# A change to a kernel

A Trainium2 kernel in raw Bass. Each change is traced through the code before it is run; then its result is given, and at the end why.

## The kernel

This version passes the check below. Parts that the changes do not touch are left out, as marked.

~~~python
from contextlib import ExitStack
import concourse.bass as bass
from concourse import mybir
F32 = mybir.dt.float32
F16 = mybir.dt.float16
ALU = mybir.AluOpType
ACT = mybir.ActivationFunctionType
AX_X = mybir.AxisListType.X
P = 128
D = 128
KC = 77
NH = 16
HD = D // NH
VSCALE = 1 / 8
FD = 2 * HD
HQ = 4
QW = HQ * KC
EPS = 1e-5
QC = 8
QG = P // QC
KT = KC + P - QC
QB = 2 * HD
Q_STEP = QC * QB * NH + NH
Q_PITCH = QC * Q_STEP
NE = 8
GB = 4
GT = GB * P
# ... lines 28 to 34 stand in the diff
def wait(eng, sem, value):
    if isinstance(value, int) and value <= 0:
        return
    eng.wait_ge(sem, value)
def inside(n, lo, hi):
    return lo <= n < hi if isinstance(n, int) else True
def slots(eng, first, lo, hi, last, body):
    for n in range(first, lo):
        body(n, n % 2)
    if hi > lo:
# ... lines 45 to 51 left out
def layernorm_constants(nc, name, stats, mean, rstd, B):
    with ExitStack() as ctx:
        def sb(n, w):
            return ctx.enter_context(nc.sbuf_tensor(f"{name}_{n}", [P, w], F32))
        diff, var, sd, newton = sb("diff", B), sb("var", B), sb("sd", B), sb("newton", B)
        step = ctx.enter_context(nc.semaphore(f"{name}_step"))
        root = ctx.enter_context(nc.semaphore(f"{name}_root"))
        with nc.Block(name=name) as block:
            @block.scalar
            def _(act):
                act.wait_ge(step, 6)
                nc.scalar.activation(sd[:, :], var[:, :], ACT.Sqrt).then_inc(root, 1)
            @block.vector
            def _(dve):
                done = 0
                def link(ins):
                    nonlocal done
                    done += 1
                    ins.then_inc(step, 1)
                    dve.wait_ge(step, done)
# ... lines 72 to 87 left out
def load_x(nc, B, x, x_all, stats):
    G = 4
    with ExitStack() as ctx:
        loaded = [ctx.enter_context(nc.semaphore(f"x_loaded{g}")) for g in range(G)]
        with nc.Block(name="load") as block:
            @block.sync
            def _(sp):
                for g in range(G):
                    own = slice(g * B // G, (g + 1) * B // G)
                    sp.dma_start(x_all[:, own, :], x[:, own, :]).then_inc(loaded[g], 16)
            @block.vector
            def _(dve):
                for g in range(G):
                    dve.wait_ge(loaded[g], 16)
                    for n in range(g * B // G, (g + 1) * B // G):
                        nc.vector.bn_stats(stats[:, n, :], x_all[:, n, :])
def feature_attention(nc, B, io, x_all, stats, mean, rstd, ident, gates):
    with ExitStack() as ctx:
        def sb(n, s, d=F32):
            return ctx.enter_context(nc.sbuf_tensor("a0_" + n, s, d))
        def parts(n, s):
# ... lines 109 to 116 stand in the diff
        head_mask = sb("head_mask", [P, 8])
        fc_w, fc_b = sb("fc_w", [P, 2, D]), sb("fc_b", [P, D])
        xn = [sb(f"xn{p}", [P, D]) for p in range(2)]
        xc = [sb(f"xc{p}", [P, P + KC]) for p in range(2)]
        feat = [sb(f"feat{p}", [P, 2, P + KC]) for p in range(2)]
        kfeat = [sb(f"kfeat{p}", [P, 2, 8, KC]) for p in range(2)]
        vfeat = [parts(f"vfeat{p}", [KC, NH, FD + 1]) for p in range(2)]
        mixed = [sb(f"mixed{p}", [P, NH, FD]) for p in range(2)]
        mixed_t = [sb(f"mixed_t{p}", [P, 2, P]) for p in range(2)]
        top, shift = ([sb(f"{n}{k}", [P, HQ]) for k in range(4)] for n in ("top", "shift"))
# ... lines 127 to 142 left out
        y_ready, x_biased, x_ready = sem("y_ready"), sem("x_biased"), sem("x_ready")
        SCALE = float(D) ** -0.5
# ... lines 145 to 148 left out
        with nc.Block(name="a0") as block:
            @block.sync
            def _(sp):
                for t, src in WEIGHTS:
                    sp.dma_start(t[:, :], src).then_inc(weights_in, 16)
                sp.dma_start(fc_w[:, :, :], io["fc_w"]).then_inc(weights_in, 16)
                def slot(n, p):
                    if inside(n, 0, B):
                        wait(sp, z_ready, n - 1)
                        sp.dma_start(xc[p][:, P:P + KC], io["ctx"][:, n, :]).then_inc(ctx_in[p], 16)
                slots(sp, 0, LO, HI, B, slot)
            @block.tensor
            def _(pe):
                def prep_turn(n, p):
                    if inside(n, 0, B):
# ... lines 164 to 166 left out
                        nc.tensor.transpose(prep_ps[:, 0:P], xn[p][:, :], ident[:, :]).then_inc(xn_t, 1)
                def prep_z(n, p):
                    if inside(n, 0, B):
# ... lines 170 to 173 left out
                        for c in range(2):
                            mm = nc.tensor.matmul(prep_ps[:, 256 * c:256 * c + P + KC], fm_w[:, c, :], xc[p][:, :],
                                                  start=True, stop=True)
                        mm.then_inc(z_ready, 1)
                def prep_value(n, p):
                    if inside(n, 0, B):
                        pe.wait_ge(feat_ready, min(n + 2, B) if isinstance(n, int) else n + 2)
# ... lines 181 to 183 left out
                        mm.then_inc(value_t, 1)
# ... lines 185 to 326 left out
            def _(dve):
# ... lines 328 to 347 left out
                def shift_by_max(n, u):
                    if inside(n, 0, B):
                        dve.wait_ge(top_ready, 4 * n + u + 1)
                        if u in ON_DVE:
                            wait(dve, prob_ready, 4 * n + u - 3)
                            nc.vector.tensor_tensor(
                                prob[u][:, :, :], score_ps[u % 2][:, 0:QW].rearrange("q (h k) -> q h k", h=HQ),
                                top[u][:, :].unsqueeze(2).broadcast_to([P, HQ, KC]), ALU.subtract).then_inc(shift_ready, 1)
# ... lines 356 to 359 left out
                def low_prob(n, u):
                    if inside(n, 0, B):
                        dve.wait_ge(prob_high, 4 * n + u + 1)
                        own = [t[:, :, :].rearrange("k h q -> k (h q)") for t in prob_t[u]]
                        nc.vector.tensor_tensor(own[1], trans_ps[u % 2][0:KC, :], own[0],
                                                ALU.subtract).then_inc(prob_low, 1)
                def low_value(n, p):
                    if inside(n, 0, B):
                        dve.wait_ge(value_high, n + 1)
                        v = prep_ps[0:KC, 0:NH * FD].rearrange("k (h f) -> k h f", h=NH)
                        nc.vector.scalar_tensor_tensor(out=vfeat[p][1][:, :, 0:FD], in0=v, scalar=VSCALE,
                                                       in1=vfeat[p][0][:, :, 0:FD], op0=ALU.mult,
                                                       op1=ALU.subtract).then_inc(value_low, 1)
# ... lines 373 to 385 left out
                def residual(n):
                    if inside(n, 0, B):
                        dve.wait_ge(y_ready, n + 1)
                        dve.wait_ge(x_biased, n + 1)
                        nc.vector.tensor_tensor(x_all[:, n, :], x_all[:, n, :], fin_ps[:, 0:D],
                                                ALU.add).then_inc(x_ready, 1)
                def statistics(n):
                    if inside(n, 0, B):
                        dve.wait_ge(x_ready, n + 1)
                        nc.vector.bn_stats(stats[:, n, :], x_all[:, n, :])
                def slot(n, p):
# ... lines 397 to 404 left out
                    shift_by_max(n, 1)
                    low_prob(n - 1, 3)
                    low_value(n, p)
                    row_max(n, 2)
                    statistics(n - 3)
                    shift_by_max(n, 2)
                    low_prob(n, 0)
                    row_max(n, 3)
                    normalize(n + 3, o)
# ... lines 414 to 419 stand in the diff
        high_ready = ctx.enter_context(nc.semaphore(f"{name}_high_ready"))
        stage = [ctx.enter_context(nc.sbuf_tensor(f"{name}_stage{k}", list(high.shape), F32))
                 for k, (_, high, _, _) in enumerate(parts)]
        with nc.Block(name=name) as block:
            @block.sync
            def _(sp):
                for k, (t, (src, _, _, _)) in enumerate(zip(stage, parts)):
                    sp.dma_start(t[:, :, :], src).then_inc(loaded[k], 16)
            @block.scalar
            def _(act):
                for k, (t, (_, high, _, scale)) in enumerate(zip(stage, parts)):
                    act.wait_ge(loaded[k], 16)
                    nc.scalar.activation(high, t[:, :, :], ACT.Copy, scale=scale).then_inc(high_ready, 1)
            @block.vector
            def _(dve):
                for k, (t, (_, high, low, scale)) in enumerate(zip(stage, parts)):
                    dve.wait_ge(high_ready, k + 1)
                    flat = [v.rearrange("p a b -> p (a b)") for v in (t[:, :, :], high, low)]
                    nc.vector.scalar_tensor_tensor(out=flat[2], in0=flat[0], scalar=scale, in1=flat[1],
                                                   op0=ALU.mult, op1=ALU.subtract)
def router(nc, name, B, io, x_all, mean, rstd, ident, x_high, x_low, logits, weights, actor=None):
    G = B // GB
    with ExitStack() as ctx:
        def sb(n, s):
            return ctx.enter_context(nc.sbuf_tensor(f"{name}_{n}", s, F32))
        def ps(n):
            return [ctx.enter_context(nc.psum_tensor(f"{name}_{n}{p}", [P, GT], F32)) for p in range(2)]
        def sem(n):
            return ctx.enter_context(nc.semaphore(f"{name}_{n}"))
# ... lines 449 to 451 left out
        turn_ps, logit_ps = ps("turn_ps"), ps("logit_ps")
        weights_in = sem("weights_in")
        xn_ready, turned, xt_ready = sem("xn_ready"), sem("turned"), sem("xt_ready")
        high_ready, low_ready = sem("high_ready"), sem("low_ready")
# ... lines 456 to 458 left out
        pieces = [[t[:, :, :].rearrange("p a b -> p (a b)").rearrange("p (g w) -> p g w", g=G) for t in (t32, high, low)]
# ... lines 460 to 462 left out
        if actor:
# ... lines 464 to 467 left out
            hidden = [sb(f"hidden{p}", [AH, GT]) for p in range(2)]
# ... lines 469 to 472 left out
            tanh_ready, hidden_ready = sem("tanh_ready"), sem("hidden_ready")
            actor_ready, actor_copied = sem("actor_ready"), sem("actor_copied")
        with nc.Block(name=name) as block:
            @block.sync
            def _(sp):
                for t, src in loads:
                    sp.dma_start(t[:, :], src).then_inc(weights_in, 16)
                for t, arrived, (src, _, _) in zip(stage, stage_in, weights):
                    sp.dma_start(t[:, :, :], src).then_inc(arrived, 16)
# ... lines 482 to 546 left out
            def _(pe):
# ... lines 548 to 563 left out
                def route(g, p):
                    if inside(g, 0, G):
# ... lines 566 to 570 left out
                        mm.then_inc(logits_ready, 1)
                def actor_out(g, p):
                    if actor and inside(g, 0, G):
                        pe.wait_ge(hidden_ready, g + 1)
                        wait(pe, actor_copied, g - 1)
                        for t in range(GB):
                            mm = nc.tensor.matmul(actor_ps[p][:, MAX_K * t:MAX_K * (t + 1)],
                                                  hidden[p][:, P * t:P * (t + 1)], w2[:, :], start=True, stop=True)
                        mm.then_inc(actor_ready, 1)
# ... lines 580 to 587 left out
            def _(act):
                act.wait_ge(weights_in, 16 * len(loads))
                def copy_xn(g, p):
                    if inside(g, 0, G):
                        act.wait_ge(turned, g + 1)
                        wait(act, low_ready, g - 1)
                        wait(act, logits_ready, g - 1)
                        nc.scalar.activation(xt[p][:, :], turn_ps[p][:, :], ACT.Copy).then_inc(xt_ready, 1)
                def pre_activation(g, p):
                    if actor and inside(g, 0, G):
                        act.wait_ge(pre_ps_ready, g + 1)
                        wait(act, hidden_ready, g - 1)
                        nc.scalar.activation(pre[p][:, :], hidden_ps[p][0:AH, :], ACT.Identity,
                                             bias=b1[:, 0:1]).then_inc(pre_ready, 1)
                def tanh(g, p):
                    if actor and inside(g, 0, G):
                        act.wait_ge(cube_ready, g + 1)
                        nc.scalar.activation(cube[p][:, :], cube[p][:, :], ACT.Tanh,
                                             scale=(2.0 / 3.141592653589793) ** 0.5).then_inc(tanh_ready, 1)
                def high_weights(g):
                    if inside(g, 0, G):
                        for arrived, (t32, high, _) in zip(stage_in, pieces):
                            act.wait_ge(arrived, 16)
                            last = nc.scalar.activation(high[:, g, :], t32[:, g, :], ACT.Copy, scale=WSCALE)
                        last.then_inc(weights_high, 1)
# ... lines 613 to 620 left out
            def _(pool):
                def low_part(g, p):
                    if inside(g, 0, G):
                        pool.wait_ge(high_ready, g + 1)
                        nc.gpsimd.tensor_tensor(x_low[:, g, :], xt[p][:, :], x_high[:, g, :],
                                                ALU.subtract).then_inc(low_ready, 1)
                def cubed(g, p):
                    if actor and inside(g, 0, G):
                        pool.wait_ge(factor_ready, g + 1)
                        nc.gpsimd.tensor_tensor(cube[p][:, :], cube[p][:, :], pre[p][:, :],
                                                ALU.mult).then_inc(cube_ready, 1)
                def slot(g, p):
# ... lines 633 to 639 stand in the diff
        probs, rank, cmp_ = sb("probs", [P, B, NE]), sb("rank", [P, B, NE]), sb("cmp", [P, B, NE])
# ... lines 641 to 646 stand in the diff
        def wide(t, n=NE):
            return t[:, :].unsqueeze(2).broadcast_to([P, B, n])
        with nc.Block(name=name) as block:
            @block.sync
            def _(sp):
# ... lines 652 to 661 stand in the diff
                def link(ins):
                    nonlocal done
                    done += 1
                    ins.then_inc(step, 1)
                    dve.wait_ge(step, done)
                l3 = logits[:, :, :].rearrange("q g (t e) -> q (g t) e", e=NE)
                link(nc.vector.tensor_reduce(one[:, :], l3, AX_X, ALU.max))
                link(nc.vector.tensor_tensor(probs[:, :, :], l3, wide(one), ALU.subtract))
                dve.wait_ge(consts_in, 32)
                if actor is not None:
# ... lines 672 to 684 left out
                link(nc.vector.tensor_copy(rank[:, :, :], after[:, :].unsqueeze(1).broadcast_to([P, B, NE])))
                for d in range(1, NE):
                    ge, front, back = cmp_[:, :, 0:NE - d], slice(0, NE - d), slice(d, NE)
                    link(nc.vector.tensor_tensor(ge, probs[:, :, front], probs[:, :, back], ALU.is_ge))
                    link(nc.vector.tensor_tensor(rank[:, :, front], rank[:, :, front], ge, ALU.subtract))
                    link(nc.vector.tensor_tensor(rank[:, :, back], rank[:, :, back], ge, ALU.add))
                link(nc.vector.tensor_tensor(rank[:, :, :], rank[:, :, :], wide(allowed), ALU.is_lt))
                link(nc.vector.tensor_tensor(probs[:, :, :], probs[:, :, :], rank[:, :, :], ALU.mult))
                if actor is None:
                    link(nc.vector.tensor_reduce(total[:, :], probs[:, :, :], AX_X, ALU.add))
# ... lines 695 to 702 stand in the diff
        def sb(n, s, d=F32):
            return [ctx.enter_context(nc.sbuf_tensor(f"{name}_{n}{k}", s, d)) for k in range(RING)]
        def ps(n, k):
            return [ctx.enter_context(nc.psum_tensor(f"{name}_{n}{p}", [P, GT], F32)) for p in range(k)]
        def sem(n):
            return ctx.enter_context(nc.semaphore(f"{name}_{n}"))
        act_out, hidden = sb("act_out", [rows, GT]), sb("hidden", [rows, GT])
        high, low = sb("high", [rows, GT], F16), sb("low", [rows, GT], F16)
        in_ps = [ps(f"in{k}_", banks) for k in range(len(w_in))]
        y_ps = ps("y", 2)
        in_ready, act_ready, hidden_ready = sem("in_ready"), sem("act_ready"), sem("hidden_ready")
        high_ready, low_ready, down_done = sem("high_ready"), sem("low_ready"), sem("down_done")
        x_ready = sem("x_ready")
# ... lines 716 to 718 left out
        def groups(eng, body):
            body(0)
            with eng.Fori(1, G) as g:
                body(g)
        def late(g, m, by, body):
            if m >= by:
                body(g, m - by)
            elif not isinstance(g, int) or g > 0:
                body(g - 1, m - by + M)
        with nc.Block(name=name) as block:
            @block.tensor
            def _(pe):
                def project(g, m):
                    for k, (wh, wl) in enumerate(w_in):
                        if k == 0:
                            wait(pe, hidden_ready, M * g + m + 1 - banks)
                        dst, own = in_ps[k][m % banks][0:rows, :], slice(rows * m, rows * (m + 1))
                        nc.tensor.matmul(dst, wh[:, 0, own], x_high[:, g, :], start=True, stop=False)
                        nc.tensor.matmul(dst, wl[:, 0, own], x_high[:, g, :], start=False, stop=False)
                        mm = nc.tensor.matmul(dst, wh[:, 0, own], x_low[:, g, :], start=False, stop=True)
                    mm.then_inc(in_ready, 1)
                def down(g, m):
                    e, c = m // per, m % per
                    pe.wait_ge(low_ready, M * g + m + 1)
                    if c == 0:
                        wait(pe, x_ready, NE * g + e - 1)
                    for t in range(GB):
                        own, dst = slice(P * t, P * (t + 1)), y_ps[e % 2][:, D * t:D * (t + 1)]
                        parts = [(high, 0), (high, 1), (low, 0)]
                        for k, (h, part) in enumerate(parts):
                            mm = nc.tensor.matmul(dst, h[m % RING][:, own], w_down[part][:, m, :],
                                                  start=(c == 0 and t == 0 and k == 0), stop=(c == per - 1 and k == 2),
                                                  skip_group_check=True)
                    mm.then_inc(down_done, 1)
                def group(g):
                    for m in range(M):
                        project(g, m)
                        late(g, m, lag, down)
                groups(pe, group)
                for m in range(M - lag, M):
                    down(G - 1, m)
            @block.scalar
            def _(act):
                def split(g, m):
                    act.wait_ge(hidden_ready, M * g + m + 1)
                    wait(act, down_done, M * g + m + 1 - RING)
                    nc.scalar.activation(high[m % RING][:, :], hidden[m % RING][:, :], ACT.Copy).then_inc(high_ready, 1)
                def group(g):
                    for m in range(M):
                        act.wait_ge(in_ready, M * g + m + 1)
                        wait(act, hidden_ready, M * g + m + 1 - RING)
                        func, scale = (ACT.Silu, 1.0 / WSCALE) if gated else (ACT.Relu, 1.0 / WSCALE ** 2)
                        nc.scalar.activation(act_out[m % RING][:, :], in_ps[0][m % banks][0:rows, :], func,
                                             scale=scale).then_inc(act_ready, 1)
                        late(g, m, 1, split)
                groups(act, group)
                split(G - 1, M - 1)
            @block.vector
            def _(dve):
                def accumulate(g, e):
                    dve.wait_ge(down_done, M * g + per * (e + 1))
                    for t in range(GB):
                        n = GB * g + t
                        wait(dve, x_ready, NE * g + e)
                        last = nc.vector.scalar_tensor_tensor(
                            out=x_all[:, n, :], in0=y_ps[e % 2][:, D * t:D * (t + 1)], scalar=scores[:, n, e, :],
                            in1=x_all[:, n, :], op0=ALU.mult, op1=ALU.add)
                    last.then_inc(x_ready, 1)
                    if e == NE - 1 and stats is not None:
                        dve.wait_ge(x_ready, NE * (g + 1))
                        for t in range(GB):
                            n = GB * g + t
                            nc.vector.bn_stats(stats[:, n, :], x_all[:, n, :])
                def finish(g, m):
                    if m % per == per - 1:
                        accumulate(g, m // per)
                def group(g):
                    for m in range(M):
                        k = m % RING
                        dve.wait_ge(act_ready, M * g + m + 1)
                        wait(dve, low_ready, M * g + m + 1 - RING)
                        dst, a = hidden[k][:, :], act_out[k][:, :]
                        src = in_ps[-1][m % banks][0:rows, :]
                        scalar, op = (1.0 / WSCALE, ALU.mult) if gated else (0.0, ALU.max)
                        nc.vector.scalar_tensor_tensor(out=dst, in0=src, scalar=scalar, in1=a, op0=op,
                                                       op1=ALU.mult).then_inc(hidden_ready, 1)
                        late(g, m, lag + 1, finish)
                groups(dve, group)
                for m in range(M - lag - 1, M):
                    finish(G - 1, m)
            @block.gpsimd
            def _(pool):
                def group(g):
                    for m in range(M):
                        k = m % RING
                        pool.wait_ge(high_ready, M * g + m + 1)
                        nc.gpsimd.tensor_tensor(low[k][:, :], hidden[k][:, :], high[k][:, :],
                                                ALU.subtract).then_inc(low_ready, 1)
                groups(pool, group)
            if out is not None:
                @block.sync
                def _(sp):
                    def group(g):
                        sp.wait_ge(x_ready, NE * (g + 1))
                        sp.dma_start(by_group[0][:, g, :], by_group[1][:, g, :]).then_inc(x_stored, 16)
                    by_group = [t.rearrange("q (g t) d -> q g (t d)", t=GB) for t in (out, x_all[:, :, :])]
                    groups(sp, group)
                    sp.wait_ge(x_stored, 16 * G)
def relative_attention(nc, B, io, x_all, stats, mean, rstd, ident, gates, q_dram, r_dram):
    with ExitStack() as ctx:
        def sb(n, s, d=F32):
            return ctx.enter_context(nc.sbuf_tensor("a1_" + n, s, d))
        def parts(n, s):
            return [sb(f"{n}_{k}", s, F16) for k in ("high", "low")]
        def ps(n):
            return ctx.enter_context(nc.psum_tensor("a1_" + n, [P, 512], F32))
        def sem(n):
            return ctx.enter_context(nc.semaphore("a1_" + n))
# ... lines 837 to 869 left out
        Q_COLS, K_COLS, V_COLS, ROW_COLS = slice(0, P), slice(P, P + KC), slice(256, 256 + D), slice(384, 384 + D)
# ... lines 871 to 877 left out
        cleared, q_zeroed = sem("cleared"), sem("q_zeroed")
# ... lines 879 to 882 left out
        rows_ready, rows_high, rows_low, q_head_ready = (sem(n) for n in ("rows", "rows_high", "rows_low", "q_head"))
# ... lines 884 to 890 left out
        y_ready, x_biased, x_ready = sem("y_ready"), sem("x_biased"), sem("x_ready")
        SCALE = float(HD) ** -0.5
# ... lines 893 to 898 left out
        with nc.Block(name="a1") as block:
# ... lines 900 to 1152 left out
            def _(dve):
# ... lines 1154 to 1247 left out
                def add_relative(n, p):
                    if inside(n, 0, B):
                        dve.wait_ge(rel_divided, n + 1)
                        dve.wait_ge(divided, n + 1)
                        nc.vector.tensor_tensor(mixed[p][:, :, :], mixed[p][:, :, :], rel[p][:, :, :],
                                                ALU.add).then_inc(mixed_ready, 1)
                def residual(n):
                    if inside(n, 0, B):
                        dve.wait_ge(y_ready, n + 1)
                        dve.wait_ge(x_biased, n + 1)
                        nc.vector.tensor_tensor(x_all[:, n, :], x_all[:, n, :], fin_ps[:, 0:D],
                                                ALU.add).then_inc(x_ready, 1)
                def statistics(n):
                    if inside(n, 0, B):
                        dve.wait_ge(x_ready, n + 1)
                        nc.vector.bn_stats(stats[:, n, :], x_all[:, n, :])
# ... lines 1264 to 1290 left out
def flamingo_kernel(nc, io, out):
    B = io["x"].shape[1]
    with ExitStack() as ctx:
        def sb(n, s):
            return ctx.enter_context(nc.sbuf_tensor(n, s, F32))
        x_all = sb("x_all", [P, B, D])
        stats, mean, rstd = sb("stats", [P, B, 6]), sb("mean", [P, B, 1]), sb("rstd", [P, B, 1])
        ident, gates = sb("ident", [P, P]), sb("gates", [P, 4])
        consts_in = ctx.enter_context(nc.semaphore("consts_in"))
        gates_ready = ctx.enter_context(nc.semaphore("gates_ready"))
        with nc.Block(name="consts") as block:
            @block.scalar
            def _(act):
                act.dma_start(ident[:, :], io["ident"]).then_inc(consts_in, 16)
                act.dma_start(gates[:, :], io["gates"]).then_inc(consts_in, 16)
                act.wait_ge(consts_in, 32)
                nc.scalar.activation(gates[:, :], gates[:, :], ACT.Tanh).then_inc(gates_ready, 1)
        load_x(nc, B, io["x"], x_all, stats)
        layernorm_constants(nc, "ln0", stats, mean[:, :, 0], rstd[:, :, 0], B)
        feature_attention(nc, B, io, x_all, stats, mean, rstd, ident, gates)
        layernorm_constants(nc, "ln1", stats, mean[:, :, 0], rstd[:, :, 0], B)
        x_high = ctx.enter_context(nc.sbuf_tensor("x_high", [P, B // GB, GT], F16))
        x_low = ctx.enter_context(nc.sbuf_tensor("x_low", [P, B // GB, GT], F16))
        logits, scores = sb("logits", [P, B // GB, GB * NE]), sb("scores", [P, B, NE, 1])
        with ExitStack() as layer:
            def parts(n, s):
# ... lines 1317 to 1327 stand in the diff
        relative_attention(nc, B, io, x_all, stats, mean, rstd, ident, gates, q_dram, r_dram)
        layernorm_constants(nc, "ln3", stats, mean[:, :, 0], rstd[:, :, 0], B)
        with ExitStack() as layer:
            def parts(n, s):
                return [layer.enter_context(nc.sbuf_tensor(f"{n}_{k}", s, F16)) for k in ("high", "low")]
            w1, w2 = parts("w1", [P, 1, NE * I1]), parts("w2", [R1, NE * C1, D])
            router(nc, "r1", B, io, x_all, mean, rstd, ident, x_high, x_low, logits,
                   [(io["w1"], *w1), (io["w2"], *w2)])
            expert_scores(nc, "e1", B, io, logits, None, scores, gates[:, 3:4])
            experts(nc, "f1", B, x_high, x_low, x_all, scores, [w1], w2, R1, C1, 4, 4, out=out)
def _layout(np, a):
    B = a["x"].shape[0]
# ... lines 1340 to 1344 left out
    d["gates"] = tile(np.stack([a["g_xattn"][0], a["g_ffn"][0], a["g_xattn"][1], a["g_ffn"][1]])[None, :], (P, 1))
# ... lines 1346 to 1348 left out
    d["fm_sign"] = np.stack([head, -1.0 * head], axis=2).reshape(P, 2 * NH).astype(np.float32)
    d["fm_b"] = tile(a["L0_xattn_fm_b"], NH)[:, None]
    d["row_sign"] = np.where(row % FD < HD, 1.0, -1.0).astype(np.float32)[:, None]
    d["head_mask"] = (row[:, None] // FD == np.arange(8)[None, :]).astype(np.float32)
    d["fc_w"] = a["L0_xattn_fc_w"].T.reshape(2, P, D).transpose(1, 0, 2)
    d["fc_b"] = tile(a["L0_xattn_fc_b"][None, :], (P, 1))
    d["r0_router"] = a["L0_ffn_router_w"].T
    d["actor_w1"] = a["L0_ffn_actor_w1"].T
    d["actor_b1"] = a["L0_ffn_actor_b1"][:, None]
    d["actor_w2"] = a["L0_ffn_actor_w2"].T
# ... lines 1359 to 1367 stand in the diff
    for n in "qkvo":
        d[f"w_{n}"] = a[f"L1_xattn_W{n}"]
    d["b_q"], d["b_k"] = a["L1_xattn_bq"][:, None], a["L1_xattn_bk"][:, None]
    by_d = np.arange(D).reshape(NH, HD).T.reshape(D)
    d["w_rows"] = a["L1_xattn_Wq"][:, by_d]
    d["b_rows"] = tile(a["L1_xattn_bq"][by_d][None, :], (P, 1))
    d["high_rows"] = (row % QB < HD).astype(np.float32)[:, None]
    d["b_v"] = tile(a["L1_xattn_bv"][:, None], (1, P))
    d["b_o"] = tile(a["L1_xattn_bo"][None, :], (P, 1))
    d["head_mask16"] = head.astype(np.float32)
# ... lines 1378 to 1383 left out
def kernel(**inputs):
# ... lines 1385 to 1389 left out
    io = {k: nc.dram_tensor(f"in_{k}", v.shape, mybir.dt.from_np(v.dtype), kind="ExternalInput").ap()
# ... lines 1391 to 1395 left out
~~~

## The check

Each version is built for the chip and then run in the instruction-level simulator with its race detector on. The run must end, and the outputs must be finite and agree with the reference within bounds. A version can fail by a data race, a semaphore race, a deadlock, NaN or inf, wrong values, a read of memory that it has not written, or a refusal by the build. The simulator fills memory that was never written with NaN and refuses most reads of bytes that still belong to an earlier tile.

## Change 1, to the kernel above

~~~diff
--- before.py
+++ after.py
@@ -28,7 +28,12 @@
 AH = 50
 MAX_K = 6
 TOP_K = 2
-I0, R0, C0 = 336, 112, 3
+I0 = 336
+M0 = NE * I0 // P
+FULL = NE * (I0 // P)
+HALF = P // 2
+REST = I0 % P - HALF
+TILES = NE + NE // 2 + 1
 I1, R1, C1 = 256, 128, 2
 WSCALE = 256.0
 RING = 8
@@ -109,8 +114,10 @@
             return [sb(f"{n}_{k}", s, F16) for k in ("high", "low")]
         def ps(n):
             return ctx.enter_context(nc.psum_tensor("a0_" + n, [P, 512], F32))
+        own_semaphores = []
         def sem(n):
-            return ctx.enter_context(nc.semaphore("a0_" + n))
+            own_semaphores.append(nc.alloc_semaphore("a0_" + n))
+            return own_semaphores[-1]
         w_rep, w_sign = sb("w_rep", [P, HD]), sb("w_sign", [P, 2 * 8 * 2])
         fm_w = sb("fm_w", [P, 2, P])
         b_rep, b_sign, fm_b = sb("b_rep", [P, 1]), sb("b_sign", [P, 1]), sb("fm_b", [P, 1])
@@ -414,6 +421,7 @@
                     shift_by_max(n, 3)
                     low_prob(n, 1)
                 slots(dve, -3, LO, HI, LAST, slot)
+        nc.clear_and_free_semaphores(own_semaphores)
 def split_float16(nc, name, parts):
     with ExitStack() as ctx:
         loaded = [ctx.enter_context(nc.semaphore(f"{name}_loaded{k}")) for k in range(len(parts))]
@@ -633,7 +641,7 @@
                     low_part(g + 1, 1 - p)
                     cubed(g, p)
                 slots(pool, -1, LO, HI, LAST, slot)
-def expert_scores(nc, name, B, io, logits, actor, scores, gate):
+def expert_scores(nc, name, B, io, logits, actor, scores, gate, ident=None, s_dram=None):
     with ExitStack() as ctx:
         def sb(n, s):
             return ctx.enter_context(nc.sbuf_tensor(f"{name}_{n}", s, F32))
@@ -641,6 +649,11 @@
         one, total = sb("one", [P, B]), sb("total", [P, B])
         after = sb("after", [P, NE])
         first, allowed, best = sb("first", [P, MAX_K]), sb("allowed", [P, B]), sb("best", [P, B])
+        if s_dram is not None:
+            by_expert, turned = sb("by_expert", [P, NE, B]), sb("turned", [P, NE * B])
+            turn_ps = ctx.enter_context(nc.psum_tensor(f"{name}_turn_ps", [P, NE * B], F32))
+            scores_ready, turn_ready, turn_copied, stored = (ctx.enter_context(nc.semaphore(f"{name}_{n}"))
+                                                             for n in ("scores_ready", "turn", "copied", "stored"))
         consts_in = ctx.enter_context(nc.semaphore(f"{name}_consts_in"))
         step = ctx.enter_context(nc.semaphore(f"{name}_step"))
         exped = ctx.enter_context(nc.semaphore(f"{name}_exped"))
@@ -652,10 +665,26 @@
                 sp.dma_start(after[:, :], io["experts_after"]).then_inc(consts_in, 16)
                 sp.dma_start(first[:, :], io["first_k"]).then_inc(consts_in, 16)
                 sp.wait_ge(consts_in, 32)
+                if s_dram is not None:
+                    sp.wait_ge(turn_copied, 1)
+                    rows = s_dram.rearrange("e (n t) -> (e n) t", t=P).rearrange("(c r) t -> r c t", r=P)
+                    sp.dma_start(rows, turned[:, :].rearrange("r (c t) -> r c t", t=P)).then_inc(stored, 16)
+                    sp.wait_ge(stored, 16)
             @block.scalar
             def _(act):
                 act.wait_ge(step, 2)
                 nc.scalar.activation(probs[:, :, :], probs[:, :, :], ACT.Exp).then_inc(exped, 1)
+                if s_dram is not None:
+                    act.wait_ge(turn_ready, 1)
+                    nc.scalar.activation(turned[:, :], turn_ps[:, :], ACT.Copy).then_inc(turn_copied, 1)
+            if s_dram is not None:
+                @block.tensor
+                def _(pe):
+                    pe.wait_ge(scores_ready, 1)
+                    flat = by_expert[:, :, :].rearrange("q e n -> q (e n)")
+                    for c in range(NE * B // P):
+                        mm = nc.tensor.transpose(turn_ps[:, P * c:P * (c + 1)], flat[:, P * c:P * (c + 1)], ident[:, :])
+                    mm.then_inc(turn_ready, 1)
             @block.vector
             def _(dve):
                 done = 0
@@ -695,8 +724,154 @@
                     link(nc.vector.tensor_scalar(total[:, :], total[:, :], 1e-8, None, ALU.add))
                     link(nc.vector.reciprocal(one[:, :], total[:, :]))
                     link(nc.vector.tensor_tensor(probs[:, :, :], probs[:, :, :], wide(one), ALU.mult))
-                flat = [t[:, :, :].rearrange("q n e -> q (n e)") for t in (scores[:, :, :, 0], probs)]
-                link(nc.vector.tensor_scalar(flat[0], flat[1], gate, 1.0 / WSCALE, ALU.mult, ALU.mult))
+                if s_dram is not None:
+                    nc.vector.tensor_scalar(by_expert[:, :, :].rearrange("q e n -> q n e"), probs[:, :, :], gate, None,
+                                            ALU.mult).then_inc(scores_ready, 1)
+                else:
+                    flat = [t[:, :, :].rearrange("q n e -> q (n e)") for t in (scores[:, :, :, 0], probs)]
+                    link(nc.vector.tensor_scalar(flat[0], flat[1], gate, 1.0 / WSCALE, ALU.mult, ALU.mult))
+def scored_experts(nc, name, B, x_high, x_low, x_all, s_dram, w_in, w_down, stats):
+    G, M, RING, LAG, BANKS = B // GB, M0, 7, 4, 3
+    with ExitStack() as ctx:
+        def sb(n, s, d=F32, k=RING):
+            return [ctx.enter_context(nc.sbuf_tensor(f"{name}_{n}{j}", s, d)) for j in range(k)]
+        def ps(n, k):
+            return [ctx.enter_context(nc.psum_tensor(f"{name}_{n}{p}", [P, GT], F32)) for p in range(k)]
+        def sem(n):
+            return ctx.enter_context(nc.semaphore(f"{name}_{n}"))
+        act_out, hidden = sb("act_out", [P, GT]), sb("hidden", [P, GT])
+        high, low = sb("high", [P, GT], F16), sb("low", [P, GT], F16)
+        share = sb("share", [P, GB, P], k=TILES)
+        gate_ps, up_ps, y_ps = ps("gate", BANKS), ps("up", BANKS), ps("y", 2)
+        share_in = [sem(f"share_in{k}") for k in range(TILES)]
+        gate_ready, up_ready, act_ready, hidden_ready = sem("gate"), sem("up"), sem("act"), sem("hidden")
+        scaled, high_ready, low_ready, down_done = sem("scaled"), sem("high"), sem("low"), sem("down")
+        x_ready = sem("x_ready")
+        def tile_of(m):
+            return m // 2 if m < FULL else m - FULL + NE
+        def pieces(k):
+            if k < NE:
+                return [(slice(0, P), slice(k, k + 1), P)]
+            if k < TILES - 1:
+                return [(slice(HALF * h, HALF * (h + 1)), slice(2 * (k - NE) + h, 2 * (k - NE) + h + 1), HALF) for h in range(2)]
+            return [(slice(REST * e, REST * (e + 1)), slice(e, e + 1), REST) for e in range(NE)]
+        def groups(eng, body):
+            for g in range(2):
+                body(g, g)
+            with eng.Fori(1, G // 2) as i:
+                for p in range(2):
+                    body(2 * i + p, p)
+        def late(g, p, m, by, body):
+            if m >= by:
+                body(g, p, m - by)
+            elif not isinstance(g, int) or g > 0:
+                body(g - 1, 1 - p, m - by + M)
+        with nc.Block(name=name) as block:
+            @block.sync
+            def _(sp):
+                by_group = s_dram.rearrange("e (g t q) -> g e t q", t=GB, q=P)
+                def group(g, p):
+                    for k in range(TILES):
+                        last = 2 * k + 1 if k < NE else k - NE + FULL
+                        wait(sp, scaled, M * (g - 1) + last + 1)
+                        for own, e, n in pieces(k):
+                            sp.dma_start(share[k][own, :, :], by_group[g, e].broadcast_to([n, GB, P])
+                                         ).then_inc(share_in[k], 16)
+                groups(sp, group)
+            @block.tensor
+            def _(pe):
+                def project(g, m):
+                    own = slice(P * m, P * (m + 1))
+                    for k, ((wh, wl), bank, ready) in enumerate(zip(w_in, (gate_ps, up_ps), (gate_ready, up_ready))):
+                        if k == 0:
+                            wait(pe, hidden_ready, M * g + m + 1 - BANKS)
+                        dst = bank[m % BANKS][:, :]
+                        nc.tensor.matmul(dst, wh[:, 0, own], x_high[:, g, :], start=True, stop=False)
+                        nc.tensor.matmul(dst, wl[:, 0, own], x_high[:, g, :], start=False, stop=False)
+                        nc.tensor.matmul(dst, wh[:, 0, own], x_low[:, g, :], start=False, stop=True).then_inc(ready, 1)
+                def down(g, p, m):
+                    pe.wait_ge(low_ready, M * g + m + 1)
+                    if m == 0:
+                        wait(pe, x_ready, g - 1)
+                    r = m % RING
+                    for t in range(GB):
+                        own, dst = slice(P * t, P * (t + 1)), y_ps[p][:, D * t:D * (t + 1)]
+                        for k, (h, part) in enumerate(((high, 0), (high, 1), (low, 0))):
+                            mm = nc.tensor.matmul(dst, h[r][:, own], w_down[part][:, m, :],
+                                                  start=(m == 0 and t == 0 and k == 0), stop=(m == M - 1 and k == 2),
+                                                  skip_group_check=True)
+                    mm.then_inc(down_done, 1)
+                def group(g, p):
+                    for m in range(M):
+                        project(g, m)
+                        late(g, p, m, LAG, down)
+                groups(pe, group)
+                for m in range(M - LAG, M):
+                    down(G - 1, 1, m)
+            @block.scalar
+            def _(act):
+                def split(g, p, m):
+                    r = m % RING
+                    act.wait_ge(scaled, M * g + m + 1)
+                    wait(act, down_done, M * g + m + 1 - RING)
+                    nc.scalar.activation(high[r][:, :], hidden[r][:, :], ACT.Copy).then_inc(high_ready, 1)
+                def group(g, p):
+                    for m in range(M):
+                        act.wait_ge(gate_ready, M * g + m + 1)
+                        wait(act, hidden_ready, M * g + m + 1 - RING)
+                        nc.scalar.activation(act_out[m % RING][:, :], gate_ps[m % BANKS][:, :], ACT.Silu,
+                                             scale=1.0 / WSCALE).then_inc(act_ready, 1)
+                        late(g, p, m, 2, split)
+                groups(act, group)
+                for m in range(M - 2, M):
+                    split(G - 1, 1, m)
+            @block.vector
+            def _(dve):
+                by_group = x_all[:, :, :].rearrange("q (g t) d -> q g (t d)", t=GB)
+                def scale(g, p, m):
+                    r, k = m % RING, tile_of(m)
+                    dve.wait_ge(hidden_ready, M * g + m + 1)
+                    if m >= FULL or m % 2 == 0:
+                        dve.wait_ge(share_in[k], (g + 1) * 16 * len(pieces(k)))
+                    nc.vector.tensor_tensor(hidden[r][:, :], hidden[r][:, :],
+                                            share[k][:, :, :].rearrange("p t q -> p (t q)"), ALU.mult).then_inc(scaled, 1)
+                def accumulate(g, p):
+                    dve.wait_ge(down_done, M * (g + 1))
+                    nc.vector.scalar_tensor_tensor(out=by_group[:, g, :], in0=y_ps[p][:, :], scalar=1.0 / WSCALE,
+                                                   in1=by_group[:, g, :], op0=ALU.mult, op1=ALU.add).then_inc(x_ready, 1)
+                def statistics(g, p):
+                    dve.wait_ge(x_ready, g + 1)
+                    for t in range(GB):
+                        nc.vector.bn_stats(stats[:, GB * g + t, :], x_all[:, GB * g + t, :])
+                def finish(g, p, m):
+                    if m == M - 1:
+                        accumulate(g, p)
+                def group(g, p):
+                    for m in range(M):
+                        r = m % RING
+                        dve.wait_ge(up_ready, M * g + m + 1)
+                        dve.wait_ge(act_ready, M * g + m + 1)
+                        wait(dve, low_ready, M * g + m + 1 - RING)
+                        nc.vector.scalar_tensor_tensor(out=hidden[r][:, :], in0=up_ps[m % BANKS][:, :],
+                                                       scalar=1.0 / WSCALE, in1=act_out[r][:, :], op0=ALU.mult,
+                                                       op1=ALU.mult).then_inc(hidden_ready, 1)
+                        late(g, p, m, 1, scale)
+                        late(g, p, m, LAG + 1, finish)
+                        if m == LAG + 2 and (not isinstance(g, int) or g > 0):
+                            statistics(g - 1, 1 - p)
+                groups(dve, group)
+                scale(G - 1, 1, M - 1)
+                accumulate(G - 1, 1)
+                statistics(G - 1, 1)
+            @block.gpsimd
+            def _(pool):
+                def group(g, p):
+                    for m in range(M):
+                        r = m % RING
+                        pool.wait_ge(high_ready, M * g + m + 1)
+                        nc.gpsimd.tensor_tensor(low[r][:, :], hidden[r][:, :], high[r][:, :],
+                                                ALU.subtract).then_inc(low_ready, 1)
+                groups(pool, group)
 def experts(nc, name, B, x_high, x_low, x_all, scores, w_in, w_down, rows, per, lag, banks, out=None, stats=None):
     G, M = B // GB, NE * per
     with ExitStack() as ctx:
@@ -1317,11 +1492,12 @@
                 return [layer.enter_context(nc.sbuf_tensor(f"{n}_{k}", s, F16)) for k in ("high", "low")]
             actor = layer.enter_context(nc.sbuf_tensor("actor", [P, B // GB, GB * MAX_K], F32))
             w_gate, w_up = parts("w_gate", [P, 1, NE * I0]), parts("w_up", [P, 1, NE * I0])
-            w_down = parts("w_down", [R0, NE * C0, D])
+            w_down = parts("w_down", [P, M0, D])
+            s_dram = nc.dram_tensor("expert_shares", [NE, B * P], F32).ap()
             router(nc, "r0", B, io, x_all, mean, rstd, ident, x_high, x_low, logits,
                    [(io["gate_w"], *w_gate), (io["up_w"], *w_up), (io["down_w"], *w_down)], actor)
-            expert_scores(nc, "e0", B, io, logits, actor, scores, gates[:, 1:2])
-            experts(nc, "f0", B, x_high, x_low, x_all, scores, [w_gate, w_up], w_down, R0, C0, 3, 3, stats=stats)
+            expert_scores(nc, "e0", B, io, logits, actor, scores, gates[:, 1:2], ident, s_dram)
+            scored_experts(nc, "f0", B, x_high, x_low, x_all, s_dram, [w_gate, w_up], w_down, stats)
         layernorm_constants(nc, "ln2", stats, mean[:, :, 0], rstd[:, :, 0], B)
         q_dram = [nc.dram_tensor(f"queries{p}", [QG * Q_PITCH], F16).ap() for p in range(2)]
         r_dram = [nc.dram_tensor(f"relative_values{p}", [P, D], F32).ap() for p in range(2)]
@@ -1359,9 +1535,12 @@
     d["actor_b2"] = tile(a["L0_ffn_actor_b2"][None, :], (P, 1))
     d["experts_after"] = tile(np.arange(NE - 1, -1, -1, dtype=np.float32)[None, :], (P, 1))
     d["first_k"] = tile(np.arange(-MAX_K, 0, dtype=np.float32)[None, :], (P, 1))
-    d["gate_w"] = a["L0_ffn_gate_w"].reshape(NE * I0, 1, D).transpose(2, 1, 0)
-    d["up_w"] = a["L0_ffn_up_w"].reshape(NE * I0, 1, D).transpose(2, 1, 0)
-    d["down_w"] = a["L0_ffn_down_w"].transpose(0, 2, 1).reshape(NE * C0, R0, D).transpose(1, 0, 2)
+    own = np.arange(NE * I0).reshape(NE, I0)
+    two = 2 * P
+    order = np.concatenate([own[:, :two].reshape(-1), own[:, two:two + HALF].reshape(-1), own[:, two + HALF:].reshape(-1)])
+    d["gate_w"] = a["L0_ffn_gate_w"].reshape(NE * I0, 1, D)[order].transpose(2, 1, 0)
+    d["up_w"] = a["L0_ffn_up_w"].reshape(NE * I0, 1, D)[order].transpose(2, 1, 0)
+    d["down_w"] = a["L0_ffn_down_w"].transpose(0, 2, 1).reshape(NE * I0, D)[order].reshape(M0, P, D).transpose(1, 0, 2)
     d["r1_router"] = a["L1_ffn_Wg"]
     d["w1"] = a["L1_ffn_W1"].transpose(1, 0, 2).reshape(D, 1, NE * I1)
     d["w2"] = a["L1_ffn_W2"].reshape(NE * C1, R1, D).transpose(1, 0, 2)
~~~

### Trace

1. The hunks, in order.
   - Constants: `M0 = NE * I0 // P` = 2688/128 = 21, `FULL` = 16, `HALF` = 64, `REST` = 80 − 64 = 16, `TILES` = 13.
   - `feature_attention`: its semaphores come from `nc.alloc_semaphore`, and `nc.clear_and_free_semaphores(own_semaphores)` follows its Block.
   - `expert_scores`: new `by_expert`, `turned`, `turn_ps`, four semaphores, a PE transpose, an ACT copy and an SP store to `s_dram`.
   - New `scored_experts`: rings of 7, 13 share tiles, 3+3+2 PSUM tiles, 22 semaphores.
   - `flamingo_kernel`: `w_down` becomes `[P, M0, D]`, `s_dram` is added, and the calls change.
   - `_layout`: gate, up and down rows are permuted by `order`.

2. Layout. `order` lists 8×256 rows, then 8×64, then 8×16, which is 2048+512+128 = 2688. Tiles m = 0..15 hold two per expert, m = 16..19 hold two experts in halves, and m = 20 holds all eight, 16 rows each. `tile_of` gives m//2, then 8..11, then 12. `pieces(8)` names experts 0 and 1, `pieces(11)` names 6 and 7, and `pieces(12)` names partitions 16e..16e+15 with expert e. The same order is applied to gate, up and down, so hidden row and down row agree.

3. Scores. Does the store put each score where the reader expects it? Transpose c gives `turned[r, 128c+t]` = flat[t, 128c+r], and 128c+r is the (e n) index. The store view `(c r) t -> r c t` writes DRAM row (e n), column t. The reader views that same memory as `e (g t q)`, with n = 4g+t and q the token, which is consistent. `turn_ps` has NE·B fp32 columns, within a bank up to B = 64; the value of B is not printed. Nothing accumulates across the transposes. The chain DVE `scores_ready`, PE `turn_ready`, ACT `turn_copied`, SP `stored` waits for 1, 1, 1 and 16. `by_expert` is written in full by the permuted `tensor_scalar` before PE reads it, and `probs` comes from linked instructions.

4. Scaling. The old path multiplied y by gate·prob/WSCALE. The new one multiplies hidden by gate·prob and y by `1.0 / WSCALE`. The product is equal. The float16 pair now splits the scaled hidden value; its remainder limits the absolute error to a tiny amount, and the sum in PSUM is fp32.

5. Ring arithmetic. 21 is divisible by 3 and by 7, so m%3 and m%7 follow the global item i = 21g+m.
   - Gate and up banks: PE waits for `hidden_ready` ≥ i−2, so item i−3 is finished. For i = 3 that is 1. The hidden instruction had waited for `act_ready`, so ACT's read of the gate bank is over too.
   - `act_out`: ACT waits for hidden_ready i−6, so item i−7 is consumed.
   - `hidden`: DVE waits for `low_ready` i−6. Pool's low for i−7 followed `high_ready`, so the ACT read and the in-place scale are also past.
   - `high`: ACT waits for `down_done` i−6. `low` inherits that through `high_ready`.

6. Share tiles. For g = 0 the SP wait value is −21+last+1 ≤ 0 and is skipped. For g = 1, k = 0 it is 2, after items 0 and 1 of group 0 are scaled. For k = 12 it is 21. DVE waits for `(g + 1) * 16 * len(pieces(k))`: 16 for k < 8, 32 for k = 8..11, 128 for k = 12. Can the shared semaphore pass early? The Trainium skill's DMA page warns that two DMAs in flight on one semaphore can fill each other's count. Here the wait names the total of all pieces issued so far, and the next group's DMAs are issued only after `scaled`, behind that wait. The odd tile m = 1 relies on the wait at m = 0 on the same DVE stream.

7. Deadlock. At global slot s PE projects s, then runs down(s−4), needing low s−4. That needs split s−4, which ACT issues in its slot s−2, and scale s−4, which DVE issues in slot s−3. Those need projections s−2 and s−3, already issued. The accumulate of a group falls at DVE slot m = 4 of the next group and needs down of item 20, which PE issues at m = 3. No cycle appears. SP at group g, tile k needs only scaled items of group g−1.

8. y banks. `down` at m = 0 waits for `x_ready` g−1, so group g−2, which used the same `y_ps[p]`, is accumulated. `start` occurs once per bank and group; later column blocks find their bits clear and overwrite, and later matmuls add, which matches the rule in the Trainium skill's PSUM page. Two statistics points: m = 6 waits for x_ready g, after the accumulate at m = 4. The tails are down 17..20, split 19..20 and scale 20; p = 1 is right for even G, which the two-step loop assumes.

9. Space. PSUM is 3+3+2 = 8 banks, exactly full, and router and score PSUM has left its ExitStack. For B = 64, SBUF in f0 holds 14+14+7+7+26 = 68 KiB of rings and shares, about 32 KiB of weights, 32 of `x_all`, 32 of `x_high`/`x_low` and a few small tensors, near 170 KiB of about 208. In the router the flat widths are 2688, divisible by G = 16 (168). The staging shape stands in left-out lines.

10. Operands. Pool touches only SBUF. The DVE accumulate has one PSUM input. The share DMA reads a broadcast source, and its destination partitions lie in dim 0. Neither DVE nor ACT writes PSUM here.

11. Semaphore clearing. Are the a0 clears ordered against later uses? The call stands after `with nc.Block(name="a0")`, so a0's streams have been closed. The next user would be `ln1`, whose `ln1_step` might receive a freed number. Whether the clear carries a barrier, and in which order numbers are reused, is not in the printed lines, and the Trainium skill does not say. This stays open as a risk without showing a failing path.

12. Weighing. Layout, counts, banks, rings and drains close. The riskiest new access is the refill of `share[k]`, closed by `wait(sp, scaled, M * (g - 1) + last + 1)`. The remaining doubt is the clear of a0's semaphores, which would appear as a semaphore race. The forecast is that the version passes.

Verdict before the run: it passes the check (chance of passing: 69 in 100).

### Result

The version failed with a semaphore race.

~~~text
SemaphoreRace: DVE (I-2501) increments semaphore 108:ln1_step from 0 to 1 but is not ordered after Pool (I-2494), which cleared it: on hardware the increment may land before that and be discarded.
~~~

## Trying a fix

Step 11 left this open. Pool I-2494 clears a0's numbers behind a0's Block; DVE I-2501 raises the reused 108, `ln1_step`, from 0 to 1 unordered after it. The repair needs every other engine to wait for Pool after the clear, on a semaphore outside `own_semaphores`.

~~~diff
--- before.py
+++ after.py
@@ -116,4 +116,5 @@
             return ctx.enter_context(nc.psum_tensor("a0_" + n, [P, 512], F32))
         own_semaphores = []
+        numbers_cleared = ctx.enter_context(nc.semaphore("a0_numbers_cleared"))
         def sem(n):
             own_semaphores.append(nc.alloc_semaphore("a0_" + n))
@@ -423,4 +424,12 @@
                 slots(dve, -3, LO, HI, LAST, slot)
         nc.clear_and_free_semaphores(own_semaphores)
+        with nc.Block(name="a0_clear") as block:
+            @block.gpsimd
+            def _(pool):
+                nc.gpsimd.memset(head_mask[:, :], 0.0).then_inc(numbers_cleared, 1)
+            for on in (block.sync, block.tensor, block.scalar, block.vector):
+                @on
+                def _(eng):
+                    eng.wait_ge(numbers_cleared, 1)
 def split_float16(nc, name, parts):
     with ExitStack() as ctx:
~~~

Pool raises `numbers_cleared` behind the clear in its stream, and the four other engines wait for it before any `ln1` instruction, so a reused number cannot be incremented early. The cost is one semaphore and a write to `head_mask`, whose a0 uses are over. The risks are that the detector does not order the memset behind the clear, or that a later fault was hidden. A pass is likelier than not. Chance of passing: 79 in 100.

The patched version passed the check.

The patched version passed in the simulator; it was not run on a chip. The memset's increment follows the clear on Pool, so the race is cured by real order and a0's clearing and freeing are kept. "every other engine to wait" is more than the message shows: it names only DVE as unordered after Pool. `ln1`'s ACT instruction waits for DVE through `step`, but `step` is itself the reused number, so a wait that ACT reaches before the clear could be met by a count that a0 left. One more semaphore, the write to `head_mask` and any start of the four other engines before the clear are given up. No second clear is printed.

## Why change 1 failed

The rule comes from the message: an increment not ordered after the clear may land first and be discarded. The Trainium skill's overview supports it: each engine has its own instruction stream, and only semaphores order them. Before the change a0's semaphores came from `ctx.enter_context(nc.semaphore("a0_" + n))`, and no clear stood in the printed lines between a0's Block and ln1.

A chip would be harmed too, by the message's words. If the increment is lost, a `dve.wait_ge(step, done)` that DVE reaches after the clear would likely never be met, as the count would fall short; not run.

The trace in hindsight. Step 11 found the place, even named `ln1_step`, and then let it go: "This stays open as a risk without showing a failing path." It opened with a0's streams having been closed, but the end of that Block covers only what stands before the clear; the hazard lies after it.

Most of the path could be followed in print, though lines 72 to 87 of `layernorm_constants` are left out. A clear must run on some engine, ln1 allocates `step` and `root` next, and no wait on another engine is printed before its DVE stream's first increment. A barrier hidden in the call, or an allocator that gave ln1 other numbers, could have saved it, and neither of these was shown. Step 12 then weighed an unclosed gap as a mere doubt and forecast a pass.

Recounted, these numbers hold: 21 tiles, 22 semaphores in f0, 8 PSUM banks, 68 KiB of rings and shares, and the slots m = 3, 4 and 6. No second fault showed, and the patched version keeps all of `scored_experts` unchanged.

To carry over. When semaphores are cleared and freed in the middle of a kernel, find the later allocations that can reuse a number and check that every increment of theirs, on whatever engine, is ordered after the clear. A Block that ended before the clear does not supply that order.
